# A change to a kernel

A Trainium2 kernel in Tile for eight cores. Each change is traced through the code before it is run; then its result is given, and at the end why.

## The inputs

From the reference program:

~~~python
kernel_name = 'mk_conv_seq_d2_conv_nchw256_6929dd'
~~~

The reference program's inputs, by name, type and shape, before any split over the cores:

~~~text
x: bfloat16 [4, 256, 64, 64]
L0_conv_Wq: bfloat16 [64, 256]
L0_conv_bq: bfloat16 [64]
L0_conv_Wk: bfloat16 [64, 256]
L0_conv_bk: bfloat16 [64]
L0_conv_Wv: bfloat16 [64, 256]
L0_conv_bv: bfloat16 [64]
L0_conv_Wo: bfloat16 [256, 64]
L0_conv_bo: bfloat16 [256]
L0_conv_gamma: bfloat16 [1]
L1_conv_Wq: bfloat16 [32, 256]
L1_conv_bq: bfloat16 [32]
L1_conv_Wk: bfloat16 [32, 256]
L1_conv_bk: bfloat16 [32]
L1_conv_Wv: bfloat16 [256, 256]
L1_conv_bv: bfloat16 [256]
L1_conv_gamma: bfloat16 [1]
~~~

## The kernel

This version passes the check below.

~~~python
import concourse.bass as bass
import concourse.tile as tile
from concourse import mybir
from concourse.libnrt import PhysicalAddress, get_dma_mask_from_physical, logical_to_physical_core_id
_DT = mybir.dt
_AF = mybir.ActivationFunctionType
_ALU = mybir.AluOpType
_AX = mybir.AxisListType
_GROUPS = [9, 9, 6, 5, 3]
_SLOW = 3
_CH = [4, 4, 5, 2, 1]
_NCH = len(_CH)
def input_shard_spec():
    return {"x": (("core_a", "core_b"), None, None, None)}
def _phys(arm, rank):
    base = arm.logical - arm.logical % 8
    return logical_to_physical_core_id(base + rank, arm.node_id_4, trn_type="TRN2")
def _mask(arm, rank):
    return get_dma_mask_from_physical(arm.pa.phys, _phys(arm, rank))
def kernel(tc, ins, outs):
    nc = tc.nc
    bf, f16, f32 = _DT.bfloat16, _DT.float16, _DT.float32
    POOL, SP = mybir.EngineType.Pool, mybir.EngineType.SP
    g = lambda n: ins[n]
    out = outs[0].rearrange("b (t p) h w -> b p t (h w)", p=128)
    PE, ACT, DVE = mybir.EngineType.PE, mybir.EngineType.Activation, mybir.EngineType.DVE
    RO = bass.bass_isa.ReduceOp
    with (
        tc.sbuf_pool(name="const", bufs=1) as cp,
        tc.sbuf_pool(name="ework", bufs=28) as ep,
        tc.sbuf_pool(name="small", bufs=4) as sp,
        tc.sbuf_pool(name="vw", bufs=2) as vp,
        tc.tile_pool(name="dram", bufs=1, space=bass.MemoryType.DRAM) as dp,
    ):
        X = cp.tile([128, 2, 4096], bf, name="X")
        ST = cp.tile([128, 2], f32, name="ST")
        SR = cp.tile([128, 2], f32, name="SR")
        XT = [cp.tile([128, 512], f16, name=f"XT{i}") for i in range(2)]
        RX = [cp.tile([128, 512], f16, name=f"RX{i}") for i in range(2)]
        ORX = [cp.tile([128, 7, 2, 128 * n], bf, name=f"ORX{i}") for i, n in enumerate(_CH)]
        OUT = [cp.tile([128, 2, 128 * n], bf, name=f"OUT{i}") for i, n in enumerate(_CH)]
        NR = cp.tile([128, 64], f32, name="NR")
        SS = cp.tile([128, 64], f32, name="SS")
        Wt = cp.tile([128, 64], f32, name="Wt")
        ACC = cp.tile([128, 1024], f32, name="ACC")
        QV = cp.tile([128, 8192], f16, name="QV", tag="QV")
        Q0 = QV[:, 0:4096]
        V0 = QV[:, 4096:8192].bitcast(f32).rearrange("p (t c) -> p t c", c=64)
        K0 = cp.tile([128, 2, 512], f16, name="K0")
        WqT = cp.tile([128, 2, 128], bf, name="WqT")
        WkT = cp.tile([128, 2, 64], bf, name="WkT")
        WvT = cp.tile([128, 2, 64], bf, name="WvT")
        WvT1 = cp.tile([128, 2, 256], bf, name="WvT1")
        Wq1T = cp.tile([128, 2, 128], bf, name="Wq1T")
        Wk1T = cp.tile([128, 2, 64], bf, name="Wk1T")
        WoT = cp.tile([128, 256], f16, name="WoT")
        GH = cp.tile([128, 448], f16, name="GH")
        GL = cp.tile([128, 192], f16, name="GL")
        GF = cp.tile([64, 192], f32, name="GF")
        B1 = cp.tile([128, 4], f32, name="B1")
        Q1 = cp.tile([128, 2048], f16, name="Q1")
        K1 = cp.tile([128, 2048], f16, name="K1")
        V1 = cp.tile([128, 32, 258], bf, name="V1")
        with (
            tc.collective(
                replica_groups=[list(range(8))],
                shared_outs=[SR[:], RX[0][:], RX[1][:], *[o[:] for o in ORX]], sems=3 + _NCH,
            ) as cc,
            tc.psum_pool(name="psum", bufs=1, reuse_waits="tile") as pp,
            tc.manual_schedule(engines={PE, ACT, DVE, SP}),
        ):
            def ps(dtype=f32, n=1024):
                return pp.tile([128, n], dtype, name="ps", tag="ps", bufs=3)
            def acc_tile(i):
                return pp.tile([128, 512], f32, name=f"acc{i}", tag=f"acc{i}", bufs=1)
            h = nc.sync.partition_id() % 2
            xv = g("x")[0].rearrange("(t p) h w -> p t (h w)", p=128)
            W = cp.tile([128, 256], bf, name="Wqk")
            SA = cp.tile([128, 1], bf, name="SA")
            col = lambda n: g(n)[:].rearrange("(p o) -> p o", o=1)
            nc.scalar.dma_start(out=W[0:64, :], in_=g("L0_conv_Wq")[:, :])
            nc.scalar.dma_start(out=W[64:128, :], in_=g("L0_conv_Wk")[:, :])
            nc.scalar.dma_start(out=SA[64:128, :], in_=col("L0_conv_bk"))
            nc.scalar.dma_start(out=SA[0:64, :], in_=col("L0_conv_bq"))
            warm = sp.tile([128, 1], f32, name="warm")
            nc.vector.memset(warm[:], 0.0)
            nc.scalar.activation(warm[:], warm[:], _AF.Exp)
            for half in range(2):
                off = h * 2048 if half == 0 else (1 - h) * 2048
                for c in range(2):
                    for ct in range(2):
                        nc.sync.dma_start(
                            out=X[:, ct, half * 2048 + c * 1024 : half * 2048 + (c + 1) * 1024],
                            in_=xv[:, ct, bass.ds(off + c * 1024, 1024)],
                        )
            Wv = cp.tile([64, 256], bf, name="Wv")
            nc.sync.dma_start(out=Wv[:], in_=g("L0_conv_Wv")[:, :])
            SB = cp.tile([128, 8], bf, name="SB")
            SF0 = cp.tile([128, 2], f32, name="SF0")
            SF = cp.tile([128, 8], f32, name="SF")
            ident = cp.tile([128, 128], bf, name="ident")
            nc.gpsimd.memset(ident[:], 0.0)
            nc.gpsimd.affine_select(
                out=ident[:], in_=ident[:], compare_op=_ALU.not_equal, fill=1.0, base=0,
                pattern=[[-1, 128]], channel_multiplier=1,
            )
            BV = cp.tile([128, 64], bf, name="BV")
            nc.gpsimd.dma_start(out=BV[:], in_=g("L0_conv_bv")[:].partition_broadcast(128))
            nc.vector.memset(SB[:], 0.0)
            for r in (0, 64):
                nc.vector.memset(SB[r + 32 : r + 34, 1:2], 1.0)
                nc.vector.memset(SB[r + 32 : r + 33, 1:2], 256.0)
                nc.gpsimd.dma_start(out=SB[r : r + 32, 0:1], in_=col("L1_conv_bq"))
                nc.gpsimd.dma_start(out=SB[r : r + 32, 1:2], in_=col("L1_conv_bk"))
            nc.gpsimd.dma_start(out=SB[:, 2:4], in_=g("L0_conv_bo")[:].rearrange("(t p) -> p t", p=128))
            nc.gpsimd.dma_start(out=SB[:, 4:6], in_=g("L1_conv_bv")[:].rearrange("(t p) -> p t", p=128))
            nc.gpsimd.dma_start(out=SB[:, 6:7], in_=g("L0_conv_gamma")[:].partition_broadcast(128))
            nc.gpsimd.dma_start(out=SB[:, 7:8], in_=g("L1_conv_gamma")[:].partition_broadcast(128))
            Wo = cp.tile([128, 2, 64], bf, name="Wo")
            nc.sync.dma_start(out=Wo[:], in_=g("L0_conv_Wo")[:, :].rearrange("(t p) c -> p t c", p=128))
            W1 = cp.tile([64, 256], bf, name="W1")
            nc.sync.dma_start(out=W1[0:32, :], in_=g("L1_conv_Wq")[:, :])
            nc.sync.dma_start(out=W1[32:64, :], in_=g("L1_conv_Wk")[:, :])
            Wv1 = cp.tile([128, 2, 256], bf, name="Wv1")
            nc.sync.dma_start(out=Wv1[:], in_=g("L1_conv_Wv")[:, :].rearrange("(t p) c -> p t c", p=128))
            g0, g1 = SF[:, 6:7], SF[:, 7:8]
            for ct in range(2):
                p = ps(bf, 256)
                nc.tensor.transpose(p[:, 0:128], W[:, ct * 128 : (ct + 1) * 128], ident[:])
                nc.vector.tensor_copy(WkT[:, ct, :], p[:, 64:128])
                nc.scalar.copy(WqT[:, ct, 0:64], p[:, 0:64])
                nc.scalar.copy(WqT[:, ct, 64:128], p[:, 0:64])
            turn = [0]
            def scratch(dtype=f32):
                turn[0] ^= 1
                s = acc_tile(turn[0])[:]
                return s if dtype == f32 else s.bitcast(dtype)
            def kproj(ch):
                p = scratch()
                for ct in range(2):
                    for s in range(2):
                        nc.tensor.matmul(
                            p[64 * s : 64 * s + 64, :], WkT[:, ct, :],
                            X[:, ct, ch * 1024 + s * 512 : ch * 1024 + s * 512 + 512],
                            start=ct == 0, stop=ct == 1,
                        )
                if ch == 0:
                    b = ps(n=2)
                    for o in range(2):
                        for r in (0, 64):
                            nc.tensor.matmul(b[r : r + 64, o : o + 1], ident[:, 64 * o : 64 * o + 64], SA[:], start=True, stop=True)
                yield
                if ch == 0:
                    nc.vector.tensor_copy(SF0[:], b[:])
                    nc.vector.tensor_scalar(K0[:, ch, :], p, SF0[:, 1:2], None, op0=_ALU.add)
                else:
                    nc.scalar.activation(K0[:, ch, :], p, _AF.Identity, bias=SF0[:, 1:2])
            def qproj(c):
                p = scratch()
                for ct in range(2):
                    nc.tensor.matmul(p, WqT[:, ct, :], X[:, ct, c * 512 : (c + 1) * 512], start=ct == 0, stop=ct == 1)
                yield
                for a, b in ((0, 128), (128, 512)) if c == 0 else ((0, 512),):
                    nc.scalar.activation(Q0[:, c * 512 + a : c * 512 + b], p[:, a:b], _AF.Identity, bias=SF0[:, 0:1])
            def wvt():
                p = scratch(bf)
                for ct in range(2):
                    nc.tensor.transpose(p[:, ct * 64 : ct * 64 + 64], Wv[:, ct * 128 : (ct + 1) * 128], ident[0:64, 0:64])
                yield
                nc.scalar.copy(WvT[:].rearrange("p a b -> p (a b)"), p[:, 0:128])
            def vproj(t0):
                p = scratch()
                for k in range(8):
                    for ct in range(2):
                        nc.tensor.matmul(
                            p[:, k * 64 : k * 64 + 64], X[:, ct, (t0 + k) * 128 : (t0 + k + 1) * 128], WvT[:, ct, :],
                            start=ct == 0, stop=ct == 1,
                        )
                yield
                nc.vector.tensor_tensor(
                    V0[:, t0 : t0 + 8, :], p.rearrange("p (k c) -> p k c", k=8),
                    BV[:].unsqueeze(1).to_broadcast([128, 8, 64]), op=_ALU.add,
                )
            def prep0():
                nc.vector.memset(Wq1T[:], 0.0)
                nc.vector.memset(Wk1T[:], 0.0)
                nc.vector.memset(V1[:, :, 256:257], 1.0)
                nc.vector.tensor_copy(SF[:], SB[:])
            def prep_a(ct):
                p = scratch(bf)
                nc.tensor.transpose(p[:, 0:64], W1[:, ct * 128 : (ct + 1) * 128], ident[0:64, 0:64])
                for et in range(2):
                    nc.tensor.transpose(p[:, 128 + et * 128 : 256 + et * 128], Wv1[:, et, ct * 128 : (ct + 1) * 128], ident[:])
                nc.tensor.transpose(p[0:64, 512:640], Wo[:, ct, :], ident[:])
                yield
                for r in (0, 64):
                    nc.scalar.copy(Wq1T[:, ct, r : r + 32], p[:, 0:32])
                nc.scalar.copy(Wk1T[:, ct, 0:32], p[:, 32:64])
                nc.scalar.copy(WvT1[:, ct, :], p[:, 128:384])
                nc.scalar.activation(WoT[0:64, ct * 128 : (ct + 1) * 128], p[0:64, 512:640], _AF.Identity, scale=g0[0:64])
                if ct == 1:
                    nc.sync.dma_start(out=WoT[64:128, :], in_=WoT[0:64, :])
            def prep_b():
                p = scratch()
                for ct in range(2):
                    nc.tensor.matmul(p[0:64, 0:128], Wo[:, ct, :], Wq1T[:, ct, :], start=ct == 0, stop=ct == 1)
                for ct in range(2):
                    nc.tensor.matmul(p[0:64, 128:192], Wo[:, ct, :], Wk1T[:, ct, :], start=ct == 0, stop=ct == 1)
                for ct in range(2):
                    nc.tensor.matmul(p[0:64, 192:448], Wo[:, ct, :], WvT1[:, ct, :], start=ct == 0, stop=ct == 1)
                yield
                nc.scalar.activation(GF[:], p[0:64, 0:192], _AF.Identity, scale=g0[0:64])
                nc.scalar.activation(GH[0:64, :], p[0:64, 0:448], _AF.Identity, scale=g0[0:64])
                nc.sync.dma_start(out=GH[64:128, :], in_=GH[0:64, :])
            def prep_c():
                p = scratch()
                for ct in range(2):
                    nc.tensor.matmul(p[:, 0:1], Wq1T[:, ct, :], SB[:, 2 + ct : 3 + ct], start=ct == 0, stop=ct == 1)
                for r in range(2):
                    for ct in range(2):
                        nc.tensor.matmul(p[64 * r : 64 * r + 64, 1:2], Wk1T[:, ct, :], SB[:, 2 + ct : 3 + ct], start=ct == 0, stop=ct == 1)
                for et in range(2):
                    for ct in range(2):
                        nc.tensor.matmul(p[:, 2 + et : 3 + et], WvT1[:, ct, et * 128 : et * 128 + 128], SB[:, 2 + ct : 3 + ct], start=ct == 0, stop=ct == 1)
                yield
                nc.vector.tensor_tensor(GL[0:64, :], GF[:], GH[0:64, 0:192], op=_ALU.subtract)
                nc.sync.dma_start(out=GL[64:128, :], in_=GL[0:64, :])
                nc.vector.scalar_tensor_tensor(B1[:, 0:2], p[:, 0:2], g0, SF[:, 0:2], op0=_ALU.mult, op1=_ALU.add)
                nc.vector.scalar_tensor_tensor(B1[:, 2:4], p[:, 2:4], g0, SF[:, 4:6], op0=_ALU.mult, op1=_ALU.add)
                nc.vector.tensor_scalar(B1[:, 2:4], B1[:, 2:4], g1, None, op0=_ALU.mult)
                nc.vector.scalar_tensor_tensor(B1[:, 2:4], SF[:, 2:4], g0, B1[:, 2:4], op0=_ALU.mult, op1=_ALU.add)
            est = {}
            eps = {}
            def energy0(c):
                t, ch = c // 2, c % 2
                p = eps[c] = ps()
                for s in range(2):
                    nc.tensor.matmul(
                        p[:, s * 512 : (s + 1) * 512], Q0[64 * s : 64 * s + 64, t * 128 : (t + 1) * 128],
                        K0[64 * s : 64 * s + 64, ch, :], start=True, stop=True,
                    )
            def softmax0(c):
                e = est[c] = ep.tile([128, 1024], f16, name="E", tag="E")
                p = eps.pop(c)
                nc.vector.tensor_reduce(NR[:, c : c + 1], p[:], op=_ALU.max, axis=_AX.X, negate=True)
                nc.scalar.activation(e[:], p[:], _AF.Exp, bias=NR[:, c : c + 1], accum_out=SS[:, c : c + 1])
            state = {}
            class Group:
                def __init__(self, t0, t1, first):
                    self.t0, self.t1, self.first = t0, t1, first
                    self.nb, self.sl = t1 - t0, slice(2 * t0, 2 * t1)
                    self.acc = None
                    self.slow = False
                def s0(self):
                    gm = sp.tile([128, 1], f32, name="gm")
                    nc.vector.tensor_reduce(gm[:], NR[:, self.sl], op=_ALU.min, axis=_AX.X, negate=not self.slow)
                    if not self.first:
                        if self.slow:
                            nc.vector.tensor_tensor(gm[:], gm[:], state["nm"][:], op=_ALU.min)
                        else:
                            nc.vector.scalar_tensor_tensor(
                                gm[:], state["nm"][:], -1.0, gm[:], op0=_ALU.mult, op1=_ALU.max
                            )
                    if self.slow:
                        d = dp.tile([128], f32, name=f"gmd{self.t0}")
                        self.gb = sp.tile([128, 128], f32, name="gb")
                        nc.sync.dma_start(out=d[:].rearrange("(p o) -> p o", o=1), in_=gm[:])
                        nc.sync.dma_start(out=self.gb[:], in_=d[:].partition_broadcast(128))
                    else:
                        self.mr = sp.tile([128, 1], f32, name="mr")
                        nc.gpsimd.partition_all_reduce(self.mr[:], gm[:], 128, RO.max)
                def s1(self):
                    self.nm = sp.tile([128, 1], f32, name="nm")
                    if self.slow:
                        nc.vector.tensor_reduce(self.nm[:], self.gb[:], op=_ALU.min, axis=_AX.X)
                    else:
                        nc.vector.tensor_scalar(self.nm[:], self.mr[:], -1.0, None, op0=_ALU.mult)
                    sl = slice(0, 64) if self.t1 == 32 else self.sl
                    nc.scalar.activation(Wt[:, sl], NR[:, sl], _AF.Exp, bias=self.nm[:], scale=-1.0)
                    self.vw = vp.tile([128, 9, 2, 64], f16, name="vw")
                    if not self.first:
                        self.al = sp.tile([128, 1], f32, name="al")
                        nc.scalar.activation(self.al[:], state["nm"][:], _AF.Exp, bias=self.nm[:], scale=-1.0)
                    state["nm"] = self.nm
                def s2(self, a, b):
                    n = b - a
                    (nc.gpsimd if self.slow else nc.vector).tensor_tensor(
                        self.vw[:, a:b, :, :],
                        V0[:, self.t0 + a : self.t0 + b, :].unsqueeze(2).to_broadcast([128, n, 2, 64]),
                        Wt[:, 2 * (self.t0 + a) : 2 * (self.t0 + b)].rearrange("p (t c) -> p t c", c=2)
                        .unsqueeze(3).to_broadcast([128, n, 2, 64]),
                        op=_ALU.mult,
                    )
                def av(self, j):
                    if j == 0:
                        self.acc = [acc_tile(0), acc_tile(1)]
                    e, ch = est.pop(2 * self.t0 + j), j % 2
                    for s in range(2):
                        nc.tensor.matmul(
                            self.acc[ch][64 * s : 64 * s + 64, :], self.vw[:, j // 2, ch, :],
                            e[:, s * 512 : (s + 1) * 512], start=j < 2, stop=j >= 2 * self.nb - 2,
                        )
                def s4(self, chs=(0, 1)):
                    for ch in chs:
                        a = ACC[:, ch * 512 : (ch + 1) * 512]
                        if self.first:
                            nc.scalar.copy(a, self.acc[ch][:])
                        else:
                            nc.vector.scalar_tensor_tensor(a, a, self.al[:], self.acc[ch][:], op0=_ALU.mult, op1=_ALU.add)
            todo = {}
            def at(c, f, *a):
                todo.setdefault(c, []).append((f, a))
            def start(f, *a):
                r = f(*a)
                if r is not None:
                    next(r)
                    flying.append([r, 2 if f is vproj else 1])
            def finish():
                for e in list(flying):
                    e[1] -= 1
                    if e[1] == 0:
                        flying.remove(e)
                        for _ in e[0]:
                            pass
            flying = []
            extra = [
                (qproj, 1), (wvt,), (prep0,), (vproj, 0), None, (qproj, 2), (prep_a, 0), (prep_a, 1), (vproj, 8), None,
                (qproj, 3), (prep_b,), (vproj, 16), None, (prep_c,), (qproj, 4), (vproj, 24), None, (qproj, 5),
                (qproj, 6), (qproj, 7),
            ]
            for i, e in enumerate(extra):
                if e:
                    at(i + 1, start, *e)
            start(kproj, 0)
            start(qproj, 0)
            finish()
            start(kproj, 1)
            energy0(0)
            finish()
            energy0(1)
            groups = []
            t0 = 0
            for n in _GROUPS:
                groups.append(Group(t0, t0 + n, t0 == 0))
                t0 += n
            ready = {}
            for G in groups[:_SLOW]:
                G.slow = True
                cl = 2 * G.t1 - 1
                at(cl, G.s0)
                at(cl + 5, G.s1)
                m = (G.nb + 1) // 2
                at(cl + 6, G.s2, 0, m)
                at(cl + 6, G.s2, m, G.nb)
                ready[cl + 8] = G
            for G in groups[_SLOW:-1]:
                cl = 2 * G.t1 - 1
                at(cl, G.s0)
                at(cl + 1, G.s1)
                m = (G.nb + 1) // 2
                d = 2 if cl > 45 else 3
                at(cl + d, G.s2, 0, m)
                at(cl + d + 1, G.s2, m, G.nb)
                ready[cl + d + 1] = G
            avq, done = [], []
            def avs(n):
                for _ in range(n):
                    if not avq or done:
                        return
                    G, j = avq.pop(0)
                    G.av(j)
                    if j == 2 * G.nb - 1:
                        done.append(G)
            for c in range(64):
                if 0 < c < 62:
                    energy0(c + 2)
                softmax0(c)
                finish()
                if c == 0:
                    energy0(2)
                if done:
                    done.pop().s4()
                avs(2 if c % 2 or c >= 44 else 1)
                for f, a in todo.pop(c, []):
                    f(*a)
                if c in ready:
                    G = ready.pop(c)
                    avq += [(G, j) for j in range(2 * G.nb)]
            L = groups[-1]
            L.s0()
            for c in sorted(todo):
                for f, a in todo[c]:
                    f(*a)
            for c in sorted(ready):
                G = ready[c]
                avq += [(G, j) for j in range(2 * G.nb)]
            avs(8)
            G = done.pop()
            assert not avq
            def kx(cs):
                p = ps()
                for i, c in enumerate(cs):
                    for ct in range(2):
                        for hf in range(2):
                            jc = hf * 4 + c
                            nc.tensor.matmul(
                                p[64 * hf : 64 * hf + 64, i * 512 : (i + 1) * 512], Wk1T[:, ct, :],
                                X[:, ct, jc * 512 : (jc + 1) * 512], start=ct == 0, stop=False,
                            )
                return p
            def qx(cs):
                p = ps()
                for i, c in enumerate(cs):
                    for ct in range(2):
                        nc.tensor.matmul(
                            p[:, i * 512 : (i + 1) * 512], Wq1T[:, ct, :], X[:, ct, c * 512 : (c + 1) * 512],
                            start=ct == 0, stop=False,
                        )
                return p
            def att(jc):
                s = jc % 2
                return (XT if jc < 4 else RX)[jc % 4 // 2][64 * s : 64 * s + 64, :], slice(64 * s, 64 * s + 64)
            def ka(p, cs, hf):
                for w, last in ((GH, False), (GL, True)):
                    for i, c in enumerate(cs):
                        a, r = att(hf * 4 + c)
                        nc.tensor.matmul(
                            p[64 * hf : 64 * hf + 64, i * 512 : (i + 1) * 512], w[r, 128:192], a, start=False, stop=last
                        )
            def qa(p, cs):
                for w, last in ((GH, False), (GL, True)):
                    for i, c in enumerate(cs):
                        a, r = att(c)
                        nc.tensor.matmul(p[:, i * 512 : (i + 1) * 512], w[r, 0:128], a, start=False, stop=last)
            def qevac(p, cs):
                nc.scalar.activation(Q1[:, cs[0] * 512 : (cs[-1] + 1) * 512], p[:], _AF.Identity, bias=B1[:, 0:1])
            HELD = (0, 1)
            def vx(jc):
                p = ps()
                for k in range(4):
                    j = jc * 4 + k
                    for ct in range(2):
                        nc.tensor.matmul(
                            p[:, k * 256 : (k + 1) * 256], X[:, ct, j * 128 : (j + 1) * 128], WvT1[:, ct, :],
                            start=k % 2 == 0 and ct == 0, stop=k % 2 == 1 and ct == 1,
                        )
                return p
            vps = [vx(jc) for jc in HELD]
            L.s1()
            for jc, p in zip(HELD, vps):
                nc.scalar.activation(
                    V1[:, jc * 4 : jc * 4 + 4, 0:256].bitcast(f16), p[:].rearrange("p (k c) -> p k c", k=4),
                    _AF.Identity, scale=g1,
                )
            wa = sp.tile([128, 64], f32, name="wa")
            gs = sp.tile([128, 1], f32, name="gs")
            nc.vector.tensor_tensor(wa[:], Wt[:], SS[:], op=_ALU.mult)
            nc.vector.tensor_reduce(gs[:], wa[:], op=_ALU.add, axis=_AX.X)
            nc.gpsimd.partition_all_reduce(ST[:, 1:2], gs[:], 128, RO.add)
            nc.vector.tensor_copy(ST[:, 0:1], L.nm[:])
            L.s2(0, L.nb)
            G.s4()
            for j in range(2 * L.nb):
                L.av(j)
            kp01 = kx((0, 1))
            qp01 = qx((0, 1))
            kp23 = kx((2, 3))
            nmask = {}
            def swap(dst, src, sem):
                for arm in tc.SwitchCoreId([POOL]):
                    rank = arm.logical % 8
                    pa = PhysicalAddress.from_phys(_phys(arm, rank ^ 1), node_id=arm.node_id_4)
                    m = _mask(arm, rank ^ 1)
                    nmask[sem] = bin(m).count("1")
                    cc.remote_dma(
                        dst, src, remote_sem=cc.sems[sem], pid=pa.pnc, routing_id=pa.rid, dma_engine_mask=m
                    )
            def swapped(dst, sem):
                cc.wait_inc(cc.sems[sem], nmask[sem], acquire=[dst])
            swap(SR[:], ST[:], 0)
            swapped(SR[:], 0)
            fo = sp.tile([128, 8], f32, name="fo")
            nc.vector.tensor_tensor(fo[:, 0:1], ST[:, 0:1], SR[:, 0:1], op=_ALU.min)
            nc.scalar.activation(fo[:, 1:2], ST[:, 0:1], _AF.Exp, bias=fo[:, 0:1], scale=-1.0)
            nc.scalar.activation(fo[:, 2:3], SR[:, 0:1], _AF.Exp, bias=fo[:, 0:1], scale=-1.0)
            nc.vector.tensor_tensor(fo[:, 3:4], fo[:, 1:2], ST[:, 1:2], op=_ALU.mult)
            nc.vector.scalar_tensor_tensor(fo[:, 4:5], SR[:, 1:2], fo[:, 2:3], fo[:, 3:4], op0=_ALU.mult, op1=_ALU.add)
            nc.vector.reciprocal(fo[:, 5:6], fo[:, 4:5])
            nc.vector.tensor_tensor(fo[:, 6:7], fo[:, 5:6], fo[:, 1:2], op=_ALU.mult)
            nc.vector.tensor_tensor(fo[:, 7:8], fo[:, 6:7], L.al[:], op=_ALU.mult)
            nc.scalar.activation(ACC[:, 512:1024], ACC[:, 512:1024], _AF.Identity, scale=fo[:, 7:8])
            nc.vector.tensor_scalar(ACC[:, 0:512], ACC[:, 0:512], fo[:, 7:8], None, op0=_ALU.mult)
            for i in range(2):
                nc.vector.scalar_tensor_tensor(
                    XT[i][:], L.acc[i][:], fo[:, 6:7], ACC[:, i * 512 : (i + 1) * 512], op0=_ALU.mult, op1=_ALU.add
                )
                swap(RX[i][:], XT[i][:], 1 + i)
            swapped(RX[0][:], 1)
            swapped(RX[1][:], 2)
            def send(c):
                for arm in tc.SwitchCoreId([POOL]):
                    rank = arm.logical % 8
                    if rank:
                        pa = PhysicalAddress.from_phys(_phys(arm, 0), node_id=arm.node_id_4)
                        cc.remote_dma(
                            ORX[c][:, rank - 1, :, :], OUT[c][:], remote_sem=cc.sems[3 + c],
                            pid=pa.pnc, routing_id=pa.rid, dma_engine_mask=_mask(arm, 0),
                        )
            def write(c):
                i0 = 128 * sum(_CH[:c])
                n = 128 * _CH[c]
                for arm in tc.SwitchCoreId([POOL, SP]):
                    rank = arm.logical % 8
                    if rank == 0:
                        for r in range(8):
                            if r == 1:
                                k = sum(
                                    bin(get_dma_mask_from_physical(_phys(arm, q), arm.pa.phys)).count("1")
                                    for q in range(1, 8)
                                )
                                cc.wait_inc(cc.sems[3 + c], k, acquire=[ORX[c][:]])
                            src = OUT[c][:] if r == 0 else ORX[c][:, r - 1, :, :]
                            lo = (r % 2) * 2048 + i0
                            nc.sync.dma_start(out=out[r // 2][:, :, lo : lo + n], in_=src)
            RES = cp.tile([128, 2, 2048], f32, name="RES", tag="QV")
            def res1(c, ct):
                a, r = att(c)
                p = ps(n=512)[:]
                nc.tensor.matmul(p, WoT[r, ct * 128 : (ct + 1) * 128], a, start=True, stop=True)
                sl = slice(c * 512, (c + 1) * 512)
                nc.vector.scalar_tensor_tensor(RES[:, ct, sl], p, B1[:, 2 + ct : 3 + ct], X[:, ct, sl], op0=_ALU.add, op1=_ALU.add)
            def vpair(jc, parts=(0, 1)):
                halves = []
                for i in parts:
                    if i == 0:
                        banks = [acc_tile(n)[:] for n in range(2)]
                    else:
                        p = ps()
                        banks = [p[:, 0:512], p[:, 512:1024]]
                    halves.append((jc + i, banks, [banks[k // 2][:, k % 2 * 256 : k % 2 * 256 + 256] for k in range(4)]))
                for c, _, o in halves:
                    if c in HELD:
                        continue
                    for k in range(4):
                        j = c * 4 + k
                        for ct in range(2):
                            nc.tensor.matmul(
                                o[k], X[:, ct, j * 128 : (j + 1) * 128], WvT1[:, ct, :],
                                start=k % 2 == 0 and ct == 0, stop=False,
                            )
                for k in range(4):
                    for c, _, o in halves:
                        a, r = att(c)
                        nc.tensor.matmul(
                            o[k], a[:, k * 128 : (k + 1) * 128], GH[r, 192:448],
                            start=c in HELD and k % 2 == 0, stop=k % 2 == 1,
                        )
                for c, banks, _ in halves:
                    for i, bank in enumerate(banks):
                        v = V1[:, c * 4 + 2 * i : c * 4 + 2 * i + 2, 0:256]
                        src = bank.rearrange("p (k c) -> p k c", k=2)
                        if c in HELD:
                            nc.vector.scalar_tensor_tensor(v, src, g1, v.bitcast(f16), op0=_ALU.mult, op1=_ALU.add)
                        else:
                            nc.scalar.activation(v, src, _AF.Identity, scale=g1)
            mxt = {}
            def rmax(u):
                ib, k = u // 4, u % 4
                if k == 0:
                    mxt[ib] = sp.tile([128, 4], f32, name="mx")
                p = ps()
                for hf in range(2):
                    r = slice(64 * hf, 64 * hf + 64)
                    nc.tensor.matmul(
                        p[:, hf * 512 : (hf + 1) * 512], Q1[r, ib * 128 : (ib + 1) * 128],
                        K1[r, k * 512 : (k + 1) * 512], start=True, stop=True,
                    )
                nc.vector.tensor_reduce(mxt[ib][:, k : k + 1], p[:], op=_ALU.max, axis=_AX.X)
                if k == 3:
                    nm = sp.tile([128, 1], f32, name="nm1")
                    hl = sp.tile([128, 2], f16, name="hl")
                    nc.vector.tensor_reduce(nm[:], mxt[ib][:], op=_ALU.max, axis=_AX.X, negate=True)
                    nc.vector.tensor_scalar(hl[:, 0:1], nm[:], 1.0 / 256, None, op0=_ALU.mult)
                    nc.vector.scalar_tensor_tensor(hl[:, 1:2], hl[:, 0:1], -256.0, nm[:], op0=_ALU.mult, op1=_ALU.add)
                    for r in (32, 96):
                        for q in range(2):
                            nc.sync.dma_start(out=Q1[r + q : r + q + 1, ib * 128 : (ib + 1) * 128], in_=hl[:, q : q + 1])
            ex = {}
            def expo(k):
                ig, jq = k // 4, k % 4
                e = ex[k] = ep.tile([128, 8, 128], bf, name="E1", tag="E")
                p = ps()
                for q in range(4):
                    for hf in range(2):
                        r = slice(64 * hf, 64 * hf + 64)
                        nc.tensor.matmul(
                            p[:, (hf * 4 + q) * 128 : (hf * 4 + q + 1) * 128],
                            K1[r, (4 * jq + q) * 128 : (4 * jq + q + 1) * 128], Q1[r, ig * 128 : (ig + 1) * 128],
                            start=True, stop=True,
                        )
                nc.scalar.activation(e[:].rearrange("p a b -> p (a b)"), p[:], _AF.Exp)
            acc1 = {}
            def av1(k):
                ig, jq = k // 4, k % 4
                e = ex.pop(k)
                if jq == 0:
                    acc1[ig] = acc_tile(ig % 2)
                for b in range(8):
                    nc.tensor.matmul(
                        acc1[ig][:, 0:257], e[:, b, :], V1[:, b // 4 * 16 + 4 * jq + b % 4, 0:257],
                        start=jq == 0 and b == 0, stop=jq == 3 and b == 7,
                    )
            ons = {}
            def norm1(ig):
                rs = sp.tile([128, 1], f32, name="rs")
                on = ons[ig] = sp.tile([128, 256], bf, name="on")
                nc.vector.reciprocal(rs[:], acc1[ig][:, 256:257])
                nc.scalar.activation(on[:], acc1[ig][:, 0:256], _AF.Identity, scale=rs[:])
            def fin1(ig):
                on = ons.pop(ig)
                p = acc1.pop(ig)[:, 320:448].bitcast(bf)
                for ct in range(2):
                    nc.tensor.transpose(p[:, ct * 128 : (ct + 1) * 128], on[:, ct * 128 : (ct + 1) * 128], ident[:])
                c = next(i for i in range(_NCH) if ig < sum(_CH[: i + 1]))
                b = ig - sum(_CH[:c])
                nc.vector.tensor_tensor(
                    OUT[c][:, :, b * 128 : (b + 1) * 128],
                    p.rearrange("p (t n) -> p t n", t=2), RES[:, :, ig * 128 : (ig + 1) * 128], op=_ALU.add,
                )
                return c if ig + 1 == sum(_CH[: c + 1]) else None
            def kevac(p, cs):
                nc.scalar.activation(K1[:, cs[0] * 512 : (cs[-1] + 1) * 512], p[:], _AF.Identity, bias=B1[:, 1:2])
            qa(qp01, (0, 1))
            qevac(qp01, (0, 1))
            ka(kp01, (0, 1), 0)
            ka(kp23, (2, 3), 0)
            q23 = [acc_tile(i) for i in range(2)]
            for i in range(2):
                for ct in range(2):
                    nc.tensor.matmul(q23[i][:], Wq1T[:, ct, :], X[:, ct, (2 + i) * 512 : (3 + i) * 512], start=ct == 0, stop=False)
            ka(kp01, (0, 1), 1)
            nc.vector.tensor_scalar(K1[:, 0:1024], kp01[:], B1[:, 1:2], None, op0=_ALU.add)
            for w, last in ((GH, False), (GL, True)):
                for i in range(2):
                    a, r = att(2 + i)
                    nc.tensor.matmul(q23[i][:], w[r, 0:128], a, start=False, stop=last)
            for i in range(2):
                nc.scalar.activation(Q1[:, (2 + i) * 512 : (3 + i) * 512], q23[i][:], _AF.Identity, bias=B1[:, 0:1])
            ka(kp23, (2, 3), 1)
            nc.scalar.activation(K1[:, 1024:2048], kp23[:], _AF.Identity, bias=B1[:, 1:2])
            resq = [(c, ct) for c in range(4) for ct in range(2)]
            rmax(0)
            vpair(0)
            rmax(1)
            vpair(2)
            rmax(2)
            rmax(3)
            vpair(4)
            rmax(4)
            rmax(5)
            vpair(6)
            rmax(6)
            rmax(7)
            LEAD = 8
            late = []
            for k in range(64 + 2):
                if k < 64:
                    expo(k)
                    if LEAD + k < 64:
                        rmax(LEAD + k)
                    if resq and k % 2 == 1:
                        res1(*resq.pop(0))
                if k >= 1 and k - 1 < 64:
                    av1(k - 1)
                    if (k - 1) % 4 == 3:
                        norm1((k - 1) // 4)
                if k >= 2 and (k - 2) % 4 == 3:
                    c = fin1((k - 2) // 4)
                    if c is not None:
                        send(c)
                        late.append((k + 12, c))
                if late and k >= late[0][0]:
                    write(late.pop(0)[1])
            for _, c in late:
                write(c)
~~~

## The check

Each version is built for the chip and then run in the instruction-level simulator with its race detector on. The run must end, and the outputs must be finite and agree with the reference within bounds. A version can fail by a data race, a semaphore race, a deadlock, NaN or inf, wrong values, a read of memory that it has not written, or a refusal by the build. The simulator fills memory that was never written with NaN and refuses most reads of bytes that still belong to an earlier tile. Tile gives a tile its slot at its first write; tiles of one tag take their slots in the order in which the code first writes them, while other ready work may be reordered; a deadlock over slots is found when the kernel is built. The race detector takes semaphore waits and drains, with what follows from them, as order. Queue order serves between TensorE's matmuls and transposes, except in the row-tile case below; on another engine it does not order a compute instruction's write after an earlier compute instruction's read, whatever the distance. It also counts as data races, when nothing orders them, two engines on one PSUM bank and 32-partition quadrant, reads included; two matmuls from different row tiles of one tiling mode into one bank and quadrant; and two Pool instructions in which different Q7 cores both read or both write the same 16 partitions, the cores being counted from each operand's start partition. A wait on an engine's compute instruction covers its earlier compute instructions. Most reads of SBUF or PSUM bytes last written under another tensor's name are refused, padding included.

## Change 1, to the kernel above

~~~diff
--- before.py
+++ after.py
@@ -434,7 +434,7 @@
                         nc.tensor.matmul(p[:, i * 512 : (i + 1) * 512], w[r, 0:128], a, start=False, stop=last)
             def qevac(p, cs):
                 nc.scalar.activation(Q1[:, cs[0] * 512 : (cs[-1] + 1) * 512], p[:], _AF.Identity, bias=B1[:, 0:1])
-            HELD = (0, 1)
+            HELD = (6, 7)
             def vx(jc):
                 p = ps()
                 for k in range(4):
@@ -529,10 +529,10 @@
                 nc.tensor.matmul(p, WoT[r, ct * 128 : (ct + 1) * 128], a, start=True, stop=True)
                 sl = slice(c * 512, (c + 1) * 512)
                 nc.vector.scalar_tensor_tensor(RES[:, ct, sl], p, B1[:, 2 + ct : 3 + ct], X[:, ct, sl], op0=_ALU.add, op1=_ALU.add)
-            def vpair(jc, parts=(0, 1)):
+            def vpair(jc, mid=None, acc=True):
                 halves = []
-                for i in parts:
-                    if i == 0:
+                for i in range(2):
+                    if i == 0 and acc:
                         banks = [acc_tile(n)[:] for n in range(2)]
                     else:
                         p = ps()
@@ -548,6 +548,8 @@
                                 o[k], X[:, ct, j * 128 : (j + 1) * 128], WvT1[:, ct, :],
                                 start=k % 2 == 0 and ct == 0, stop=False,
                             )
+                    if mid and c == jc:
+                        mid()
                 for k in range(4):
                     for c, _, o in halves:
                         a, r = att(c)
@@ -634,12 +636,12 @@
             qevac(qp01, (0, 1))
             ka(kp01, (0, 1), 0)
             ka(kp23, (2, 3), 0)
+            ka(kp01, (0, 1), 1)
+            nc.vector.tensor_scalar(K1[:, 0:1024], kp01[:], B1[:, 1:2], None, op0=_ALU.add)
             q23 = [acc_tile(i) for i in range(2)]
             for i in range(2):
                 for ct in range(2):
                     nc.tensor.matmul(q23[i][:], Wq1T[:, ct, :], X[:, ct, (2 + i) * 512 : (3 + i) * 512], start=ct == 0, stop=False)
-            ka(kp01, (0, 1), 1)
-            nc.vector.tensor_scalar(K1[:, 0:1024], kp01[:], B1[:, 1:2], None, op0=_ALU.add)
             for w, last in ((GH, False), (GL, True)):
                 for i in range(2):
                     a, r = att(2 + i)
@@ -650,25 +652,30 @@
             nc.scalar.activation(K1[:, 1024:2048], kp23[:], _AF.Identity, bias=B1[:, 1:2])
             resq = [(c, ct) for c in range(4) for ct in range(2)]
             rmax(0)
-            vpair(0)
             rmax(1)
+            vpair(0, mid=lambda: rmax(2))
+            rmax(3)
+            vpair(6, acc=False)
             vpair(2)
-            rmax(2)
-            rmax(3)
-            vpair(4)
-            rmax(4)
+            def first():
+                expo(0)
+                rmax(4)
+            vpair(4, mid=first)
+            expo(1)
             rmax(5)
-            vpair(6)
             rmax(6)
+            expo(2)
             rmax(7)
-            LEAD = 8
+            av1(0)
+            rmax(8)
+            LEAD = 6
             late = []
-            for k in range(64 + 2):
-                if k < 64:
+            for k in range(2, 64 + 2):
+                if 3 <= k < 64:
                     expo(k)
                     if LEAD + k < 64:
                         rmax(LEAD + k)
-                    if resq and k % 2 == 1:
+                    if resq and (k == 4 or k % 2 == 1):
                         res1(*resq.pop(0))
                 if k >= 1 and k - 1 < 64:
                     av1(k - 1)
~~~

### Trace

1. Hunks, in order.
 - `HELD = (6, 7)`: `vx(6)` and `vx(7)` fill the two early `ps` tiles; their f16 results go to `V1[:, 24:32, 0:256]`.
 - `vpair(jc, mid=None, acc=True)`: with `acc=False`, both halves use tag `ps`.
 - `if mid and c == jc: mid()`: a callback inside the X loop, after the first half's X matmuls.
 - `ka(kp01, (0, 1), 1)` and the `K1[:, 0:1024]` evacuation move ahead of the `q23` tiles (tags `acc0`, `acc1`).
 - The lead-in order of `rmax`, `vpair`, `expo` and `av1` is rewritten; `LEAD` is 6; the loop starts at k=2; `expo` runs from k=3; `res1` also runs at k=4.

2. Held chunks: are the inputs present, and is every chunk of V1 made exactly once? `vx(6)` reads `X[:, ct, 3072:3584]` and `vx(7)` reads 3584:4096, both loaded at the start; `WvT1` comes from `prep_a`. The early evacuation writes `V1[:, 24:28]` and `V1[:, 28:32]` through the f16 view of the same tensor. In `vpair(6)` both c=6 and c=7 meet `continue`, so only the attention matmuls run. Their flag is `start=c in HELD and k % 2 == 0`: in each bank k=0 (or 2) starts and clears the bank's bits, and k=1 (or 3) writes the other 256 columns without start. By the Trainium skill's PSUM page, clear bits give an overwrite, so nothing stale is added. DVE then does `src*g1 + v.bitcast(f16)` with one PSUM input, which is legal. Chunks 0 and 1 now take the X matmuls, the attention matmuls on top and the ACT evacuation. The calls 0, 6, 2, 4 cover chunks 0 to 7.

3. Does `att` match? `att(6)` is `RX[1][0:64]`, `att(7)` is `RX[1][64:128]`, the peer's half, as is X from column 2048 on. `att(0)` and `att(1)` are `XT[0]`. `GH[r, 192:448]` uses the same rows. Both `swapped` calls on RX precede all of this.

4. Row tiles sharing a bank? In `vpair(6)`, c=6 uses rows 0:64 into its two banks, c=7 rows 64:128 into two others. In kp01, bank i receives hf 0 from `att(i)` and hf 1 from `att(4+i)`; both have row parity i%2. In q23, bank i has parity i. Each `rmax` or `expo` bank hf uses rows of hf only. No bank sees two row tiles of one mode within a tile's life; between lives, the evacuation that reads the old tile stands as the ordering.

5. Moved `ka(kp01, (0, 1), 1)`: it needs RX[0], which needs the peer's XT[0]. Could that wait hold something the peer needs? XT and both swaps are issued before this point and depend only on `L.acc`, ACC and `fo`. Nothing in the moved matmuls feeds them. `q23` first writes acc0 and acc1 after the `XT[i]` instructions have read `L.acc`. K1's evacuation still follows the last kp01 matmul (GL, hf 1).

6. Slots of `ps` (three) by first write. After kp01, qp01, kp23 (evacuated by DVE, ACT, ACT): rmax0 a, rmax1 b, then `vpair(0)` writes acc0/acc1 for c=0, and mid runs rmax2 in c. The second half's `p` was named earlier, but its first write comes after mid, so it takes a. Then, in order of first write, come rmax3, p6, p7, vpair2's p, expo0, rmax4, vpair4's p, expo1, rmax5, rmax6, expo2, rmax7, rmax8. Each reuse waits for a reader already issued.

7. Can engine order turn one of these into a cycle? At `vpair(4, mid=first)`, PE does the c=4 X matmuls into acc0/acc1 (after vpair2's ACT reads), then expo0, rmax4, the c=5 X matmuls, then attention. ACT's order is the vpair0 and vpair2 evacuations, exp 0, then the vpair4 evacuation, agreeing with PE's. DVE's is rmax3's reduce and hl, the four held instructions, rmax4. The open acc tiles wait for nothing that waits for them. No cycle arises.

8. Is Q1's maximum ready for `expo`? `expo(0)` reads `Q1[r, 0:128]` including rows 32, 33, 96, 97, written by SP DMAs in `rmax(3)`, issued before it. The DMA comes after the matmuls of rmax0..3 that need those rows still zero, and rmax4 reads columns 128:256. `expo(1)` to `expo(3)` use the same block. `expo(4)` at k=4 needs rmax7, issued before the loop. Generally, before `expo(4m)` the loop has issued up to rmax(4m+5), and 4m+3 is needed. At the end, k=57 issues rmax63 and `expo(60)` follows.

9. Is any index skipped or doubled? `rmax` 0..8 run before the loop; k=3 gives 9, up to 63 at k=57. `expo` 0, 1, 2 before; 3..63 in the loop. `av1(0)` before; k=2 does `av1(1)`, k=3 `av1(2)`, k=4 `av1(3)` and `norm1(0)`; k=64 does `av1(63)`, and k=65 `fin1(15)`. `ex.pop` always finds its key.

10. Is V1 complete for early `av1`? `av1(0)` reads tiles 0..3 and 16..19, chunks 0 and 4; `vpair(4)` precedes it. `av1(2)` reads 8..11 and 24..27, chunks 2 and 6; `vpair(6)` and `vpair(2)` came earlier. The `acc_tile(0)` of `av1(0)` waits for vpair4's evacuation. `av1(4)` at k=5 takes acc1, also free after vpair4.

11. RES before `fin1`? The `resq` pops fall at k=3, 4, 5, 7, 9, 11, 13, 15: eight for eight entries. `fin1(0)` at k=5 reads `RES[:, :, 0:128]` for both ct; (0,0) is written at k=3, (0,1) at k=4. Without the k==4 term the second would arrive at k=5, still before `fin1` in that trip. `fin1(4)` at k=21 finds chunk 1 long finished.

12. Pools: E has 28 slots, and at most a few E1 tiles are open (expo 0 to 2 before `av1(0)`). `mx`, `nm1` and `hl` have four slots, and `rmax` leads by at most two blocks. No tile is added to SBUF. Signatures: every `vpair` call passes `jc` positionally, with `mid` or `acc` by name; `first` and the lambda return nothing needed.

13. Weighing: the changes are permutations whose producers still come first. The riskiest new access is `expo(0)` inside `vpair(4)`, reading Q1 rows 32 and 96; it is closed by `nc.sync.dma_start(out=Q1[r + q : ...` in `rmax(3)`, issued two `vpair` calls earlier and tracked on Q1. Next is the interleaved slot order of the mid callbacks, closed by step 6. No fault was found; a pass is forecast.

Verdict before the run: it passes the check (chance of passing: 88 in 100).

### Result

The version passed the check.

## Why change 1 passed

A near version read memory that it had not written, or went out of bounds:

~~~text
concourse.bass_interp.WorkerFailure: Worker process crashed during simulation: 1 (exit code 1), 2 (exit code 1), 5 (exit code 1), 6 (exit code 1), 7 (exit code 1), 8 (exit code 1)
Worker 1 raised RuntimeError: Attempt to read data for sbuf tensor RES_2594 (id: 146) accessed memory that's potentially conflicting with
- QV_129 (line 46, id: 27)
(The other workers' errors are in this exception's `raised`, and on stderr.)
~~~

From that version to this one:

~~~diff
--- before.py
+++ after.py
@@ -676,5 +676,5 @@
                     if LEAD + k < 64:
                         rmax(LEAD + k)
-                    if resq and k % 2 == 1 and k > 4:
+                    if resq and (k == 4 or k % 2 == 1):
                         res1(*resq.pop(0))
                 if k >= 1 and k - 1 < 64:
~~~

The weakest place is the residual RES, filled by `res1` in the same loop that `fin1` reads it from. `fin1(0)` runs at k=5 and reads `RES[:, :, ig * 128 : (ig + 1) * 128]` with ig=0, that is both ct planes of columns 0:128. The queue `resq` starts with (0,0) and (0,1), so both must be popped by k=5; within a trip, `res1` is issued before `fin1`.

The earlier loop popped at k=1 and k=3. The new loop starts at k=2 and guards this block with `3 <= k < 64`, so the pop at k=1 is gone. `if resq and (k == 4 or k % 2 == 1)` pops at k=3, 4, 5, 7, 9, 11, 13 and 15, so the pair is complete at k=4.

The near version's `k > 4` moves the first pops to k=5 and k=7. At k=5 only `RES[:, 0, 0:512]` is written, and `fin1(0)` also reads plane 1. RES has `tag="QV"`, so those bytes were last written as QV; the message names exactly RES and QV. The message gives no instruction, but the add in `fin1` is the only reader of RES in the code, and only `fin1(0)` comes before plane 1 is written at k=7.

The rule comes from the check: most reads of bytes last written under another tensor's name are refused. Later blocks are safe: `fin1(4)` at k=21 needs entries popped at k=5 and k=7.

On a chip. No chip run of this version is shown, and a pass in the simulator leaves that open.

The trace in hindsight. The forecast was right. Step 11 decided it: it listed the eight pops, put `fin1(0)` at k=5 and saw that both ct planes are ready. It did not mention that RES takes over QV's bytes, which is what a late pop would have exposed, but its ordering closes that risk.

Recounted: eight pops for eight entries, `rmax` 9 to 63 at k=3 to 57, `expo` 3 to 63 in the loop.

The pass settles, for the simulator, the slot order with the `mid` callbacks in steps 6 and 7 and the early Q1 read in step 8. Steps 4 and 6 lean on Tile's tracking for order between tile lives.

To carry over. When a software-pipelined loop loses its first trips, recount every queue popped inside it against the first trip that reads the result, over all planes that read covers, especially where the result reuses another tensor's slot.
